# Two-layer transformer: self-attention, cross-attention to a context, gated feed-forward

A Trainium2 kernel in Tile, and a series of changes to it. Each change is traced through the code, then its result is given.

The kernel keeps each batch's residual in `xs` as four tiles of 128 tokens and runs two layers of self-attention, cross-attention and a gated feed-forward over it. Attention rounds in `main` put scores, maxima and value products in PSUM, while other work (norms, projections, context loads, output projections) waits in named deques that `steps` drains between rounds. A cost model, `Pace`, estimates when each of eight one-slot PSUM banks is free and picks the bank for the next tile; it affects choice, while the tile framework's semaphores keep reads after writes. Norms are computed token-major, transposed into `hT` with features on partitions, and consumed by the query, key, value and feed-forward matmuls. `project` and `ff_main` add their products back into `xs`, and the last layer stores `xs` tile by tile to `out`.

## The inputs

The reference program's inputs, by name, type and shape:

~~~text
x: float32 [4, 512, 320]
ctx_768: float32 [4, 1601, 192]
L0_xattn_n1_g: float32 [320]
L0_xattn_n1_b: float32 [320]
L0_xattn_q1: float32 [320, 320]
L0_xattn_k1: float32 [320, 320]
L0_xattn_v1: float32 [320, 320]
L0_xattn_o1_w: float32 [320, 320]
L0_xattn_o1_b: float32 [320]
L0_xattn_n2_g: float32 [320]
L0_xattn_n2_b: float32 [320]
L0_xattn_q2: float32 [320, 320]
L0_xattn_k2: float32 [192, 320]
L0_xattn_v2: float32 [192, 320]
L0_xattn_o2_w: float32 [320, 320]
L0_xattn_o2_b: float32 [320]
L0_xattn_n3_g: float32 [320]
L0_xattn_n3_b: float32 [320]
L0_xattn_ff_w1: float32 [320, 2560]
L0_xattn_ff_b1: float32 [2560]
L0_xattn_ff_w2: float32 [1280, 320]
L0_xattn_ff_b2: float32 [320]
L1_xattn_n1_g: float32 [320]
L1_xattn_n1_b: float32 [320]
L1_xattn_q1: float32 [320, 320]
L1_xattn_k1: float32 [320, 320]
L1_xattn_v1: float32 [320, 320]
L1_xattn_o1_w: float32 [320, 320]
L1_xattn_o1_b: float32 [320]
L1_xattn_n2_g: float32 [320]
L1_xattn_n2_b: float32 [320]
L1_xattn_q2: float32 [320, 320]
L1_xattn_k2: float32 [192, 320]
L1_xattn_v2: float32 [192, 320]
L1_xattn_o2_w: float32 [320, 320]
L1_xattn_o2_b: float32 [320]
L1_xattn_n3_g: float32 [320]
L1_xattn_n3_b: float32 [320]
L1_xattn_ff_w1: float32 [320, 2560]
L1_xattn_ff_b1: float32 [2560]
L1_xattn_ff_w2: float32 [1280, 320]
L1_xattn_ff_b2: float32 [320]
~~~

## The kernel

This version passes the check below. Parts that the changes do not touch are left out, as marked.

~~~python
from collections import deque
from contextlib import ExitStack
import concourse.bass as bass
import concourse.tile as tile
from concourse import mybir
from concourse.masks import make_identity
from concourse._compat import with_exitstack
F32 = mybir.dt.float32
F32R = mybir.dt.float32r
I32 = mybir.dt.int32
AF = mybir.ActivationFunctionType
ALU = mybir.AluOpType
AX = mybir.AxisListType
PSUM = bass.MemoryType.PSUM
B, N, D = 4, 512, 320
S2, CTX = 1601, 192
H, DH = 20, 16
FF = 4 * D
L = 2
EPS = 1e-5
P = 128
NQ = N // P
W = N // 2
G, HG = 5, 4
GD = HG * DH
SLOT = 32
GT = GD // SLOT
VW = DH + 1
NC2 = (S2 + P - 1) // P
DK = [(0, 0, 112), (1, 112, 112), (2, 224, 96)]
CK = [(0, 0, 96), (1, 96, 96)]
KB = CTX // 32
QT = (NC2 - 1) * 32
TAIL = S2 - 4 * QT
PIECE = 140
HALF = (QT + 32) // 2
NHC = FF // P
AHEAD = 8
PARTS = [(0, 2 * HG), (2 * HG, H)]
FK = [(0, 0, P), (1, P, P)]
REST = D - 2 * P
NAMES = (
    "n1_g n1_b q1 k1 v1 o1_w o1_b n2_g n2_b q2 k2 v2 o2_w o2_b n3_g n3_b ff_w1 ff_b1 ff_w2 ff_b2"
).split()
class Pace:
    def __init__(self):
# ... lines 47 to 52 left out
        self.opens = {}
    def first(self):
        i = min(range(8), key=lambda i: self.free[i])
        assert self.free[i] < 1e8, self.bank_of
        return i
    def give(self, i, t):
        self.bank_of = {n: k for n, k in self.bank_of.items() if k != i}
        self.bank_of[t.tensor.name] = i
        self.opens[i] = self.free[i]
        self.free[i] = 1e9
    def unread(self, t):
        b = self.bank_of[t.tensor.name]
        self.free[b] = self.ready[b]
    def see(self, r):
        i = r.ins
        kind = type(i).__name__
        banks = {self.bank_of.get(x.bass_ap.tensor.name) for x in list(i.ins) + list(i.outs) if hasattr(x, "bass_ap")}
        banks.discard(None)
        sizes = []
        for x in list(i.outs) + list(i.ins):
            if hasattr(x, "bass_ap"):
                n = 1
                for _, k in list(x.ap)[1:]:
                    n *= k
                sizes.append(n)
        if kind == "InstMatmult":
            (b,) = banks
            mode = tuple(i.tile_size or (P, P))
            if mode != self.mode:
                self.at["PE"] = max([self.at["PE"], *self.tiles.values()]) + 0.25
                self.tiles, self.mode = {}, mode
            pos = tuple(i.tile_position or (0, 0))
            self.at["PE"] = max(self.at["PE"], self.opens.get(b, 0.0) + 0.1)
            one = i.ins[0].dtype == F32R
            cost = max(sizes[0] * (1 if one else 4) / 2280, 0.06)
            self.tiles[pos] = max(self.tiles.get(pos, 0.0), self.at["PE"]) + cost
            self.ready[b] = self.tiles[pos]
            return r
        eng = "ACT" if "Activat" in str(i.engine) else "DVE"
        n = max(sizes)
        cost, more, late = (0.112 + n / 1400, 0.16, 0.1) if eng == "ACT" else (0.065 + n / 960, 0.16, 0.17)
        if eng == "DVE" and not banks:
            cost = 0.13 + n / 5900 if "Transpose" in kind else 0.18 + n / 960
        start = max([self.at[eng]] + [self.ready[b] + late for b in banks])
        self.at[eng] = start + cost
        for b in banks:
            self.free[b] = start + cost + more
        return r
# ... lines 101 to 108 left out
def kernel_body(ctx: ExitStack, tc: tile.TileContext, x, context, ws, out):
    nc = tc.nc
    dma = nc.sync.dma_start
    const = ctx.enter_context(tc.tile_pool(name="const", bufs=1))
    wpool = ctx.enter_context(tc.tile_pool(name="weights", bufs=1))
    one = ctx.enter_context(tc.tile_pool(name="one", bufs=1))
    two = ctx.enter_context(tc.tile_pool(name="two", bufs=2))
    three = ctx.enter_context(tc.tile_pool(name="three", bufs=3))
    dram = ctx.enter_context(tc.tile_pool(name="dram", bufs=1, space=bass.MemoryType.DRAM))
    ps = ctx.enter_context(tc.tile_pool(name="ps", bufs=1, space=PSUM))
    pace_of = Pace()
    see = pace_of.see
    def bank(name, shape=(P, 512)):
        i = pace_of.first()
        t = ps.tile(list(shape), F32, tag=f"bank{i}", name=name)
        pace_of.give(i, t)
        return t
    ctx.enter_context(tc.manual_schedule())
    ident = const.tile([P, P], F32, name="ident")
    make_identity(nc, ident)
    mvs = [const.tile([P, 6, 2], F32, name=f"mv{i}") for i in range(2)]
    for mv in mvs:
        nc.gpsimd.memset(mv[:, NQ:], 1.0)
    columns_of = const.tile([P, NC2 * H * VW + SLOT - VW], F32, name="vals")
    nc.gpsimd.memset(columns_of, 1.0)
    vals = columns_of[:, : NC2 * H * VW].rearrange("p (c h w) -> p c h w", h=H, w=VW)
    nmax = [const.tile([P, (HG + 1) * NQ], F32, name=f"nmax{i}") for i in range(2)]
    for nm in nmax:
        nc.gpsimd.memset(nm[:, HG * NQ :], 0.0)
    kbuf = [const.tile([P, 4 * QT + P], F32, name=f"kT{i}") for i in range(4)]
    qbuf = [const.tile([P, 2, 2, N // 2], F32, name=f"q{i}") for i in range(5)]
    mrows = [const.tile([P, N], F32, name=f"m{i}") for i in range(2)]
    for m in mrows:
        nc.gpsimd.memset(m, 0.0)
    units_of = const.tile([P, P], F32, name="units")
# ... lines 144 to 147 left out
    xrows = [const.tile([P, NQ * D + W3 - D], F32, name=f"x{b}") for b in range(B)]
# ... lines 149 to 154 left out
        def part(t):
            dma(out=xs[b][:, t], in_=src[:, t])
            loaded[b] = clock["round"] if t == NQ - 1 else 1 << 30
        return [lambda t=t: part(t) for t in range(NQ)]
    wself = wpool.tile([P, 9 * D], F32, name="wself")
    wq1, wk1, wv1 = (wself[:, i * 3 * D : (i + 1) * 3 * D].rearrange("p (k d) -> p k d", d=D) for i in range(3))
    wo = wpool.tile([P, 3, D], F32, name="wo")
    w1 = wpool.tile([P, 2, 2 * FF], F32, name="w1")
# ... lines 163 to 167 left out
    w1r = wpool.tile([P, FF], F32, name="w1r")
    w2 = wpool.tile([P, NHC, D], F32, name="w2")
# ... lines 170 to 177 left out
    own = const.tile([P, 7, N], F32, name="pr")
# ... lines 179 to 185 left out
    def half_place():
        these = outs[at_place["kind"]]
        these.rotate(1)
        return these[0]
    def place():
        these = places[at_place["kind"]]
        at_place["i"] = (at_place["i"] + 1) % len(these)
        return these[at_place["i"]]
    b1 = wpool.tile([P, 2 * NHC], F32, name="b1")
    brow = [wpool.tile([P, D], F32, name=f"brow{i}") for i in range(2)]
    lng = [wpool.tile([P, 3], F32, name=f"lng{i}") for i in range(3)]
    lnb = [wpool.tile([P, 3], F32, name=f"lnb{i}") for i in range(3)]
    loads = deque()
    def now(fs):
        for f in fs:
            f()
    def load_rows(t, w, chunks):
        return [lambda k=k, at=at, n=n: dma(out=t[:n, k, :], in_=w[at : at + n, :]) for k, at, n in chunks]
    def load_columns(t, v, chunks):
        with nc.allow_non_contiguous_dma(reason="a vector's elements go to partitions"):
            for k, at, n in chunks:
                dma(out=t[:n, k : k + 1], in_=v[at : at + n].rearrange("(p o) -> p o", o=1))
    def load_row(t, v):
        dma(out=t, in_=v.rearrange("(o d) -> o d", o=1).to_broadcast([P, D]))
    def load_bias(l, i):
        if i > 2:
            l, i = l + 1, i - 3
        if l < L:
            load_row(brow[(3 * l + i) % 2], ws[l][("o1_b", "o2_b", "ff_b2")[i]])
# ... lines 215 to 220 left out
    def load_self(l):
        return [lambda: load_norm(l, 0)] + [
            f for t, n in ((wq1, "q1"), (wk1, "k1"), (wv1, "v1")) for f in load_rows(t, ws[l][n], DK)
        ]
    def load_out(l, name):
        return load_rows(wo, ws[l][name], DK)
    def load_cross(l):
        def quarter(t, n, i):
            dma(out=t[i * 32 : (i + 1) * 32], in_=ws[l][n].rearrange("(k p) d -> p k d", p=32))
# ... lines 230 to 236 left out
        def small():
            load_norm(l, 2)
            with nc.allow_non_contiguous_dma(reason="a vector's elements go to partitions"):
                dma(out=b1, in_=ws[l]["ff_b1"].rearrange("(c p) -> p c", p=P))
# ... lines 241 to 311 left out
    ALIKE = ("project", "early", "proj", "values")
    LIGHT = 0.01
    stage = [0] * B
    start = {"on": True}
    def step_bank(shape, name):
        return bank(name, shape)
    def warm(n):
        ps = step_bank([P, 512], "wps")
        for _ in range(n):
            see(nc.tensor.matmul(ps[:, : 4 * P], lhsT=ident, rhs=fill, start=True, stop=True))
        pace_of.unread(ps)
    def yes():
        return True
    def add(chain, cost, f, due, ready=yes, soon=yes):
        chains[chain].append((cost if isinstance(cost, tuple) else (cost,), due, ready, soon, f))
    def late_by(n):
        if clock["tiles"] is None or sum(chains[n][0][0]) < 0.1:
            return 0
        return 0 if (n in ALIKE) == clock["tiles"] else 3
    def pick(heavy=True):
        heads = [
            (q[0][1] + late_by(n), n)
            for n, q in chains.items()
            if q and (heavy or sum(q[0][0]) < 0.1) and q[0][2]() and q[0][3]() and (q[0][0][0] != LIGHT or clock["lights"] > 0 and (clock["beside"] or q[0][1] <= clock["round"] + 0))
        ]
        return min(heads)[1] if heads else None
    def run(chain):
        costs, _, ready, _, f = chains[chain].popleft()
        assert ready(), chain
        f()
        clock["credit"] -= sum(costs)
# ... lines 343 to 354 left out
    def next_cost():
        name = pick()
        return None if name is None else sum(chains[name][0][0])
    def tick():
        clock["round"] += 1
        clock["credit"] = max(-2.0, min(4.0, clock["credit"] + pace()))
    def steps(beside, lights=1):
        tick()
        clock["lights"], clock["slots"] = lights, 4
        clock["tiles"] = True if beside is None else None
        done = 0
        clock["beside"] = beside is not None
        heavy = True
        while True:
            name = pick(heavy)
            if name is None:
                break
            cost = sum(chains[name][0][0])
            if cost >= 0.1:
                share = (2.2, 1.1) if beside else (9.0, 9.0) if beside is False else (0.5, 0.75, 1.5)
                least = cost * share[done] if done < len(share) else 3.0
                if clock["credit"] < (3.0 if beside is False else least):
                    if beside is not None:
                        break
                    heavy = False
                    continue
                done += 1
                clock["beside"] = True
                if clock["tiles"] is not None:
                    clock["tiles"] = name in ALIKE
            run(name)
            if cost == LIGHT:
                clock["lights"] -= 1
            clock["slots"] -= name == "slots"
        clock["tiles"] = None
        clock["beside"] = True
    def until(test, name):
        while not test():
            assert chains[name], name
            run(name)
    def guess_root(var, a=None):
        a, h, y = (
            a if i == 0 and a is not None else two.tile([P, 3, 3], F32, tag=f"root{i}", name=f"root{i}")[:, :, :2]
            for i in range(3)
        )
        z = two.tile([P, 6], F32, tag="root3", name="root3").rearrange("p (a b) -> p a b", b=2)
        if var is not None:
            see(nc.vector.tensor_scalar(a, var, EPS, None, ALU.add))
        see(nc.vector.tensor_scalar(
            z.bitcast(I32), a.bitcast(I32), 1, None, ALU.logical_shift_right
        ))
        see(nc.vector.tensor_scalar(y.bitcast(I32), z.bitcast(I32), -1, 0x5F3759DF, ALU.mult, ALU.add))
        eng = nc.vector if start["on"] else nc.gpsimd
        eng.tensor_scalar(h, a, -0.5, None, ALU.mult)
        return h, y, z
    def better_root(h, y, z):
        eng = nc.vector if start["on"] else nc.gpsimd
        eng.tensor_tensor(z, y, y, ALU.mult)
        eng.tensor_tensor(z, z, h, ALU.mult)
        if start["on"]:
            eng.scalar_tensor_tensor(y, z, 1.5, y, ALU.add, ALU.mult)
            return
        eng.tensor_scalar(z, z, 1.5, None, ALU.add)
        eng.tensor_tensor(y, y, z, ALU.mult)
    hn_used = []
    readers = []
    def may_overwrite():
        return len(readers) < 2 or readers[-2]()
    def add_norm(l, b, i, put, done, due):
        xb = xs[b]
        s = {}
        def stats(t):
            if t == 0:
                hn_used.append(b)
                mvs.reverse()
                s["mv"] = mvs[0]
            if t == 0:
                s["plain"] = start["on"]
            if s["plain"]:
                st = three.tile([P, 6], F32, tag="st6", name="st6")
                see(nc.vector.bn_stats(st, xb[:, t, :]))
                see(nc.vector.bn_aggr(s["mv"][:, t, :], st))
                return
            if t == 0:
                s["st"] = two.tile([P, NQ, 6], F32, tag="st24", name="st24")
            see(nc.vector.bn_stats(s["st"][:, t, :], xb[:, t, :]))
        def join():
            s["round"] = -1
            if s["plain"]:
                return
            st, mv = s["st"], s["mv"]
            apart = two.tile([P, NQ], F32, tag="apart", name="apart")
            mean, var = mv[:, :NQ, 0], mv[:, :NQ, 1]
            nc.gpsimd.tensor_tensor(apart, st[:, :, 1], st[:, :, 4], ALU.subtract)
            nc.gpsimd.tensor_tensor(mean, st[:, :, 1], st[:, :, 4], ALU.add)
            nc.gpsimd.tensor_tensor(var, st[:, :, 2], st[:, :, 5], ALU.add)
            nc.gpsimd.tensor_tensor(apart, apart, apart, ALU.mult)
            nc.gpsimd.tensor_scalar(mean, mean, 0.5, None, ALU.mult)
            nc.gpsimd.tensor_scalar(apart, apart, 0.25, None, ALU.mult)
            nc.gpsimd.tensor_scalar(var, var, 1.0 / D, None, ALU.mult)
            nc.gpsimd.tensor_tensor(var, var, apart, ALU.add)
            s["a"] = two.tile([P, 3, 3], F32, tag="root0", name="root0")[:, :, :2]
            nc.gpsimd.tensor_scalar(s["a"], mv[:, :, 1], EPS, None, ALU.add)
            s["round"] = clock["round"]
        def root(step):
            if step == 0:
                s["root"] = guess_root(s["mv"][:, :, 1]) if s["plain"] else guess_root(None, s["a"])
                s["rstd"] = [s["root"][1][:, t // 2, t % 2 : t % 2 + 1] for t in range(NQ)]
            for _ in range(step + 1):
                better_root(*s["root"])
            s["round"] = clock["round"]
        def normalise(t):
            if t == 0:
                s["hn"] = one.tile([P, NQ, D + REST], F32, tag="hn", name="hn")
                s["apart"] = i < 2 and not start["on"]
            if i < 2 and not start["on"]:
                apart = s["hn"][:, t, : 3 * (W3 // 3 + 1)].rearrange("p (k n) -> p k n", k=3)[:, :, : W3 // 3]
                nc.gpsimd.tensor_scalar(
                    apart, xrows[b][:, t * D : t * D + W3],
                    s["mv"][:, t, 0:1], s["rstd"][t], ALU.subtract, ALU.mult,
                )
                s["round"] = clock["round"]
                return
            for to, at, n in ((0, 0, D), (D, D - REST, REST))[: 1 + i // 2]:
                see(nc.vector.tensor_scalar(
                    s["hn"][:, t, to : to + n], xb[:, t, at : at + n],
                    s["mv"][:, t, 0:1], s["rstd"][t], ALU.subtract, ALU.mult,
                ))
            s["round"] = clock["round"]
        def turn(k, at, n):
            if k == 0:
                s["hT"] = two.tile([P, 3, N], F32, tag="hT", name="hT")
                readers.append(done)
            ps = step_bank([P, N], "hps")
            n += REST if n == REST else 0
            for t in range(NQ):
                to = at + (k if s["apart"] else 0)
                see(nc.tensor.transpose(ps[:n, t * P : (t + 1) * P], s["hn"][:, t, to : to + n], ident))
            if start["on"] and k == 1:
                see(nc.vector.tensor_scalar(
                    s["hT"][:n, k, :], ps[:n, :],
                    lng[i][:n, k : k + 1], lnb[i][:n, k : k + 1], ALU.mult, ALU.add,
                ))
            else:
                see(nc.scalar.activation(
                    s["hT"][:n, k, :], ps[:n, :], AF.Identity,
                    bias=lnb[i][:n, k : k + 1], scale=lng[i][:n, k : k + 1],
                ))
            for t in () if start["on"] else ((0,), (1,), (2, 3))[k]:
                nc.gpsimd.tensor_tensor(xb[:, t, :], xb[:, t, :], brow[(3 * l + i) % 2], ALU.add)
            if k == 2:
                hn_used.pop()
                put(s["hT"])
        for t in range(NQ):
            add(
                "norm", LIGHT, lambda t=t: stats(t), due - 28 + t,
                (lambda: stage[b] == 3 * l + i and not hn_used and b in loaded) if t == 0 else yes,
                (lambda: b == 0 or clock["round"] >= loaded[b] + 5) if t == 0 else yes,
            )
        add("norm", 0.0, join, due - 24)
        for step in range(2):
            add(
                "norm", 0.0 if step else LIGHT, lambda step=step: root(step), due - 24 + step, yes,
                lambda: clock["round"] > s["round"],
            )
        for t in range(NQ):
            add(
                "norm", LIGHT, lambda t=t: normalise(t), due - 19 + t, yes,
                (lambda: clock["round"] >= s["round"] + 1) if t == 0 else yes,
            )
        for k, at, n in (DK if i < 2 else FK + [(2, 2 * P, REST)]):
            add(
                "norm", 0.58, lambda k=k, at=at, n=n: turn(k, at, n), due - 6 + 2 * k,
                may_overwrite if k == 0 else yes, lambda: clock["round"] >= s["round"] + 1,
            )
    CGRP = [(c0, min(2, NC2 - c0)) for c0 in range(0, NC2, 2)]
    ctx_in = {}
    def load_context(b, i):
        c0, n = CGRP[i]
        t = ctx_room[i % 2]
        rows = min(S2, (c0 + n) * P) - c0 * P
        full = rows // P
        if full:
            dma(
                out=t[:, :full, :],
                in_=context[b, c0 * P : (c0 + full) * P, :].rearrange("(c p) d -> p c d", p=P),
            )
        if rows % P:
            see(nc.vector.memset(t[rows % P // SLOT * SLOT :, full, :], 0.0))
            dma(out=t[: rows % P, full, :], in_=context[b, (c0 + full) * P : S2, :])
        ctx_in[b, i] = t, clock["round"]
    saved = [dram.tile([P, KB, QT + 32], F32, name=f"ctxT{b}") for b in range(B)]
    saved_tail = [dram.tile([CK[0][2], 2, TAIL], F32, name=f"tail{b}") for b in range(B)]
    outs_of = [dram.tile([G, P, N], F32, name=f"outs{b}") for b in range(B)]
    one_over = [dram.tile([H, N], F32, name=f"over{b}") for b in range(B)]
    def add_context(l, b, put, due, free):
        s = {}
        def tiles():
            s["cT"] = one.tile([P, KB, QT + 32], F32, tag="ctxT", name="ctxT")
            s["tail"] = one.tile([CK[0][2], 2, TAIL], F32, tag="tail", name="tail")
        def later(n):
            return lambda: clock["round"] >= s["round"] + n
        def load(k):
            if k == 0:
                tiles()
                dma(out=s["tail"], in_=saved_tail[b])
            dma(out=s["cT"][:, k : k + 2, :], in_=saved[b][:, k : k + 2, :])
            s["round"] = clock["round"]
        def save(k):
            dma(out=saved[b][:, k, :], in_=s["cT"][:, k, :])
            s["round"] = clock["round"]
        if l:
            for k in range(0, KB, 2):
                add("context", 0.0, lambda k=k: load(k), due - 14 + k, free if k == 0 else yes, later(2) if k else yes)
            add("context", 0.0, lambda: put(s), due - 2, yes, later(4))
            return
        def turn(i):
            if i == 0:
                tiles()
            c0, n = CGRP[i]
            t, _ = ctx_in.pop((b, i))
            for c in range(n):
                at = (c0 + c) * 32
                see(nc.vector.transpose(s["cT"][:, :, at : at + 32], t[:, c, :]))
            if i + 2 < len(CGRP):
                load_context(b, i + 2)
            if i + 1 == len(CGRP):
                s["last"] = t
        def tail():
            ps = step_bank([P, 2, P], "cps")
            for k, at, w in CK:
                see(nc.tensor.transpose(ps[:w, k, :TAIL], s["last"][:TAIL, 0, at : at + w], ident[:TAIL, :TAIL]))
            w = CK[0][2]
            see(nc.scalar.copy(s["tail"], ps[:w, :, :TAIL]))
            s["round"] = clock["round"]
            put(s)
        for i in range(len(CGRP)):
            add(
                "context", LIGHT, lambda i=i: turn(i), due - 2 * (len(CGRP) - i), free if i == 0 else yes,
                lambda i=i: clock["round"] >= ctx_in[b, i][1] + 4,
            )
        add("context", 0.3, tail, due)
        add("context", 0.0, lambda: dma(out=saved_tail[b], in_=s["tail"]), due, yes, later(2))
        for k in range(KB):
            add("context", 0.0, lambda k=k: save(k), due, yes, later(2))
    def lead(u):
        if u.i == 0:
            return 0
        return units[u.i - (AHEAD - 1 if u.early else 2 if u.m == 0 else 1)].start
    def tiles_of(n):
        return [(f, min(SLOT, n - f)) for f in range(0, n, SLOT)]
    held = {"open": 0}
    def split(x, high):
        eng = nc.vector if start["on"] else nc.gpsimd
        eng.tensor_scalar(high.bitcast(F32R), x, 1.0, None, ALU.mult)
        eng.tensor_tensor(x, x, high, ALU.subtract)
    def rows_of(t, s):
        return t.rearrange("(r s) n -> s r n", s=2)[s]
# ... lines 613 to 615 left out
    def room(kind):
        n = asked[kind] - 2
        return n < 0 or len(sent[kind]) > n and clock["round"] >= sent[kind][n] + 3
    def empty(kind, left):
        while len(groups[kind]) > left:
            g = groups[kind].popleft()
            while g:
                g.popleft()()
    def stages(kind="stage"):
# ... lines 625 to 631 left out
        else:
            t = two.tile([P, 2, N // 2], F32, tag="stage", name="stage")
# ... lines 634 to 637 left out
        def last():
            done()
            sent[kind].append(clock["round"])
            for u in us:
                setattr(u, name, -9 if start["on"] else clock["round"])
# ... lines 643 to 650 left out
    def ready_at(r):
        return lambda: clock["slots"] > 0 and clock["round"] >= r
# ... lines 653 to 671 left out
            def free():
                return last is None or last.made["kv" if last.cross else "k"] == G and last.vmade[1] == last.nch
            if u.cross and not u.early:
                add_context(u.l, u.b, lambda s: u.own.update(kv=s["cT"], tail=s["tail"]), keys_due - 3 * apart - 2, free)
            def hold_context():
                until(lambda: "kv" in u.own, "context")
                u.kvT = u.own["kv"]
# ... lines 679 to 791 left out
        def unread():
            return u.n < 4 or u.early or attn[u.n - 4].scored == attn[u.n - 4].nch
        def free():
            return all(v.other is None or v.other.scored == v.other.nch for v in mates or [u])
# ... lines 796 to 814 left out
        def values(i, c):
            h0, h1 = PARTS[i]
            w = (h1 - h0) * DH
            ps = step_bank([P, 512], "vps")
            r = TAIL if u.cross else P
            source = u.own["tail"] if u.cross else u.kvT
            at = 0 if u.cross else c * P
            for k, _, n in tail_k:
                for f, m in tiles_of(r):
                    see(nc.tensor.matmul(
                        ps[f : f + m, :w],
                        lhsT=source[:n, k, at + f : at + f + m],
                        rhs=wv[:n, k, h0 * DH : h1 * DH],
                        start=(k == 0),
                        stop=(k == len(tail_k) - 1),
                    ))
            see(nc.scalar.copy(vals[:r, c, h0:h1, 0:DH], ps[:r, :w].rearrange("p (h d) -> p h d", d=DH)))
            u.vmade[i] += 1
# ... lines 833 to 854 left out
            def free(c, user=user):
                return u.kvT is not None and (user is None or user.valued > min(c, user.nch - 1))
# ... lines 857 to 866 left out
    def max_pairs(u):
# ... lines 868 to 872 left out
        u.pm = two.tile([P, NQ, HG, ns], F32, tag="pm", name="pm") if ns > 1 else None
# ... lines 874 to 891 left out
            def reduce():
                for j, ps in zip(heads, pss):
                    see(nc.vector.tensor_reduce(to[:, j : j + 1], ps, AX.X, ALU.max, negate=(ns == 1)))
            keys = slice(u.k0 + s * 512, u.k0 + (s + 1) * 512)
            return passes(heads, pss, t, keys), reduce
        def rest_two(heads):
# ... lines 898 to 906 left out
            def reduce():
                for j, ps in zip(heads, pss):
                    see(nc.vector.tensor_reduce(
                        u.pm[:, :, j, full], ps[:, : NQ * w].rearrange("p (t w) -> p t w", w=w), AX.X, ALU.max
                    ))
# ... lines 912 to 916 left out
        if rest:
            for q, heads in zip(pairs, ((2, 3), (0, 1))):
                q.append([lambda heads=heads: rest_two(heads)])
        return pairs
    def max_reduce(u):
        if u.pm is not None:
            see(nc.vector.tensor_reduce(
                u.nm.rearrange("p (j t) -> p t j", t=NQ), u.pm, AX.X, ALU.max, negate=True
            ))
    def max_end(u):
        room = two.tile([P, SLOT + 2 * NQ], F32, tag="nm2", name="nm2")
        both = room[:, :SLOT]
        turned = two.tile([P, SLOT], F32, tag="turned", name="turned")
        high, low = (both.rearrange("p (j e t) -> p e j t", j=HG, e=2)[:, e] for e in range(2))
        nm = u.nm.rearrange("p (j t) -> p j t", t=NQ)
        apart = room.rearrange("p (j e t) -> p e j t", j=HG + 1, e=2)[:, 0]
        see(nc.vector.tensor_scalar(apart.bitcast(F32R), u.nmax, 1.0, None, ALU.mult))
        see(nc.vector.tensor_tensor(low, nm, high, ALU.subtract))
        see(nc.vector.transpose(turned, both))
        to = u.mrow.rearrange("(n s) (t i r) -> s i n t r", s=DH, t=NQ, r=SLOT)[0]
        for i in range(P // SLOT):
            queue = (nc.sync, nc.scalar)[i % 2] if start["on"] else nc.sync
            queue.dma_start(out=to[i], in_=turned[i * SLOT : (i + 1) * SLOT, :])
    def add_finish(u):
        now = clock["round"]
        def turn():
            dma(out=outs_of[u.b][u.g], in_=u.o)
            if u.g == G - 1:
                divide()
        def divide():
            s = {"round": clock["round"]}
            room = one.tile([P, N], F32, tag="oturn", name="oturn")
            w = N // 4
            rows = outs_of[u.b].rearrange("g (j s) n -> (g j) s n", s=SLOT)
            def then(n, f, cost=0.0, ready=yes):
                def g():
                    f()
                    s["round"] = clock["round"]
                add("over", cost, g, now - 20, ready, lambda: clock["round"] >= s["round"] + n)
            def load(k, at, n):
                if k == 0:
                    held["open"] += 1
                    s["aT"] = one.tile([P, 3, N], F32, tag="aT", name="aT")
                dma(out=s["aT"][:n, k, :], in_=rows[at // DH : (at + n) // DH, :DH, :])
            def times(k, n):
                nc.gpsimd.tensor_tensor(s["aT"][:n, k, :], s["aT"][:n, k, :], room[:n], ALU.mult)
            def spread(k, at, n):
                dma(
                    out=room[:n],
                    in_=one_over[u.b][at // DH : (at + n) // DH].rearrange("h (o n) -> h o n", o=1).to_broadcast(
# ... lines 967 to 969 left out
            each = one_over[u.b].rearrange("h (q w) -> (h q) w", w=w)
            then(3, lambda: dma(out=room[: 4 * H, :w], in_=rows[:, DH, :].rearrange("h (q w) -> h q w", w=w)))
            for k, at, n in DK:
                then(1, lambda k=k, at=at, n=n: load(k, at, n), 0.0, (lambda: not held["open"]) if k == 0 else yes)
                if k == 0:
                    then(2, lambda: see(nc.vector.reciprocal(room[: 4 * H, :w], room[: 4 * H, :w])), LIGHT)
                    then(1, lambda: dma(out=each, in_=room[: 4 * H, :w]))
            for k, at, n in DK:
                then(3 if k == 0 else 1, lambda k=k, at=at, n=n: spread(k, at, n))
                then(2, lambda k=k, n=n: times(k, n))
            then(1, lambda: end(s["aT"]))
        def project(aT, t, part):
            cols = slice(part * D // 2, (part + 1) * D // 2)
            ps = step_bank([P, 512], "ops")
            for k, at, n in DK:
                for f, m in tiles_of(P):
                    see(nc.tensor.matmul(
                        ps[f : f + m, : D // 2],
                        lhsT=aT[:n, k, t * P + f : t * P + f + m],
                        rhs=wo[:n, k, cols],
                        start=(k == 0),
                        stop=(k == 2),
                    ))
            see(nc.vector.tensor_tensor(xs[u.b][:, t, cols], ps[:, : D // 2], xs[u.b][:, t, cols], ALU.add))
        def end(aT):
            now = clock["round"]
            for t in range(NQ):
                for part in range(2):
                    add(
                        "project", (0.317,) * 3, lambda t=t, part=part: project(aT, t, part),
                        now + 6 + u.nch * t + u.nch // 2 * part, yes, lambda: clock["round"] >= now + 3,
                    )
            add("project", 0.0, done, now + 6 + u.nch * NQ)
        def done():
            held["open"] -= 1
            after(u)
        add("divide", 0.0, turn, now - 20, yes, lambda: clock["round"] >= now + 3)
    late = []
    def flush():
        for f in late:
            f()
        late.clear()
    def round_of(scores, maxima, turn=False):
        todo = [f() for f in scores] + [f() for f in maxima]
        order = []
        for k, (passes, _) in enumerate(todo):
            at = 2 if turn and k >= len(scores) else 0
            for f in passes:
                order.append((at, k, len(order), f))
                at += 1 if len(passes) == 8 or len(passes) == 5 and f is not passes[-1] else 2
        for *_, f in sorted(order, key=lambda x: x[:3]):
            f()
        for _, then in todo:
            then()
    def main(u, give, nxt):
        pr = {}
        if at_place["kind"] != u.kind:
            at_place.update(kind=u.kind, i=min(at_place["i"], len(mine) - 1))
        def score(n, j):
            h, cs = u.parts[n]
            r = min(P, u.nkeys - cs[0] * P)
            rows = slice(j * SLOT, (j + 1) * SLOT)
            st = bank("st")
            if h is None:
                rhs = [u.q[rows, :, e] for e in range(2)]
                less = u.mrow[rows, :]
                to = [st[:r, :]]
                whole = st[:r, :]
            else:
                rhs = [u.q[rows, h, e] for e in range(2)]
                less = u.mrow[rows, h * W : (h + 1) * W].rearrange("p (o n) -> p o n", o=1).to_broadcast([SLOT, 2, W])
                to = [st[:r, i * W : (i + 1) * W] for i in range(2)]
                whole = st[:r, :].rearrange("p (o n) -> p o n", o=2)
            def product(e, i):
                at = u.k0 + u.cols[cs[i]]
                see(nc.tensor.matmul(
                    to[i], lhsT=u.kT[rows, at : at + r].bitcast(F32R), rhs=rhs[e].bitcast(F32R), start=(e == 0 and i == 0), stop=False
                ))
            def less_maximum():
                see(nc.tensor.matmul(
                    whole,
                    lhsT=units_of[rows, :r].bitcast(F32R),
                    rhs=less.bitcast(F32R),
                    start=False,
                    stop=True,
                ))
            def exponential():
                p = place()
                see(nc.scalar.activation(p[:r], st[:r], AF.Exp))
                pr[n, j] = p
            return [lambda e=e, i=i: product(e, i) for e in range(2) for i in range(len(cs))] + [less_maximum], exponential
        last = nxt is None or nxt.kind == "ff"
        def values(n):
            h, cs = u.parts[n]
            if u.g in (0, 2):
                until(lambda: units[u.i - u.g].vmade[u.g // 2] > cs[-1], "values")
            ps = bank("av")
            r = min(P, u.nkeys - cs[0] * P)
            w = N if h is None else W
            at = 0 if h is None else h * W
            for i, c in enumerate(cs):
                for j in range(HG):
                    head = (c * H + u.g * HG + j) * VW
                    see(nc.tensor.matmul(
                        ps[j * SLOT : (j + 1) * SLOT, :w],
                        lhsT=columns_of[:r, head : head + SLOT],
                        rhs=pr[n, j][:r, i * W : i * W + w],
                        start=(i == 0),
                        stop=(i == len(cs) - 1),
                    ))
            for j in range(HG):
                del pr[n, j]
            if h != 0:
                u.valued = cs[-1] + 1
            if n == 0:
                u.o = three.tile([P, N], F32, tag="o", name="o")
            to, ps = u.o[:, at : at + w], ps[:, :w]
            if cs[0] == 0:
                see((nc.vector.tensor_copy if last else nc.scalar.copy)(to, ps))
            elif last:
                see(nc.vector.tensor_tensor(to, ps, to, ALU.add))
            else:
                vo = place() if h is None else half_place()
                see(nc.scalar.copy(vo, ps))
                nc.gpsimd.tensor_tensor(to, to, vo, ALU.add)
            if n == len(u.parts) - 1:
                add_finish(u)
        for c in range(u.nch):
            extra = []
            if last:
                round_of([lambda j=j: score(c, j) for j in range(HG)], [])
                tick()
            else:
                for odd in range(2):
                    if odd:
                        tick()
                    pair, rounds = give(2 * c + odd)
                    extra += rounds
                    round_of([lambda j=j: score(c, j) for j in ((2, 3) if odd else (0, 1))], pair, odd)
            u.scored = c + 1
            if extra:
                round_of([], extra[0])
            flush()
            late.append(lambda c=c: values(c))
            steps(None, 1 if extra or c == u.nch - 1 else 2)
            for i, e in enumerate(extra[1:]):
                if i and next_cost() is not None:
                    run(pick())
                round_of([], e)
            if not last and c == u.nch - 3:
                max_reduce(nxt)
                max_end(nxt)
            if loads:
                loads.popleft()()
    ff_read = []
    norms = deque(u for u in units if u.g == 0)
    def add_norms(i):
        while norms and norms[0].i <= i + (1 if norms[0].kind == "ff" else AHEAD + 1 if norms[0].early else 6):
            u = norms.popleft()
            if u.kind == "ff":
                add_norm(u.l, u.b, 2, lambda t, u=u: setattr(u, "hT", t), lambda u=u: u in ff_read, u.start - 4)
            else:
                def done(u=u):
                    return u.made["q"] == G and (u.cross or u.made["k"] == G and u.vmade[1] == u.nch)
                due = lead(u) - 10
                add_norm(u.l, u.b, int(u.cross), lambda t, u=u: u.own.update(h=t), done, due)
    def ff_main(u, give, nxt):
        done = 0
        def beside(room, n):
            nonlocal done
            if room:
                for extra in give(done, True)[1]:
                    round_of([], extra)
            done += n
            if done == u.steps - 1 and nxt is not None and nxt.kind != "ff":
                max_reduce(nxt)
                max_end(nxt)
            steps(True)
            for _ in range(n - 1):
                steps(False)
        hc = one.tile([P, 5, N], F32, tag="ctxT", name="hid")
        hid = [hc[:, i, :] for i in range(5)]
        def full(c, pss, ahead):
            for i, ps in enumerate(pss):
                for k, at, n in FK:
                    see(nc.tensor.matmul(
                        ps,
                        lhsT=w1[:, k, i * FF + c * P : i * FF + (c + 1) * P],
                        rhs=u.hT[:, k, :],
                        start=ahead and k == 0,
                        stop=not ahead and k == 1,
                    ))
        def rests(c, pss, ahead):
            for e in range(2):
                for i, ps in enumerate(pss[e]):
                    rows = slice(i * REST, (i + 1) * REST)
                    see(nc.tensor.matmul(
                        ps,
                        lhsT=w1r[rows, (c + e) * P : (c + e + 1) * P],
                        rhs=u.hT[rows, 2, :],
                        start=ahead,
                        stop=not ahead,
                    ))
        def gate(c, pss):
            gl = mine[5 + c % 2]
            see(nc.scalar.activation(gl, pss[1], AF.Gelu, bias=b1[:, NHC + c : NHC + c + 1]))
            if c >= len(hid):
                hid.append(mine[c - 5])
            see(nc.vector.scalar_tensor_tensor(hid[c], pss[0], b1[:, c : c + 1], gl, ALU.add, ALU.mult))
        def banks():
            return [[bank("fps"), bank("fps")] for e in range(2)]
        pss = None
        for c in range(0, NHC, 2):
            ahead = pss is not None
            if not ahead:
                beside(True, 2)
                pss = banks()
            for e in range(2):
                if e or ahead:
                    beside(ahead and not e, 2)
                full(c + e, pss[e], not ahead)
# ... lines 1191 to 1196 left out
            for e in range(2):
                gate(c + e, these[e])
        ff_read.append(u)
        for t in range(NQ):
            ps = bank("yps")
            for c in range(NHC):
                see(nc.tensor.matmul(
                    ps[:, :D],
                    lhsT=hid[c][:, t * P : (t + 1) * P],
# ... lines 1206 to 1208 left out
                ))
            see(nc.vector.tensor_tensor(xs[u.b][:, t, :], ps[:, :D], xs[u.b][:, t, :], ALU.add))
            if u.l == L - 1:
                dma(out=out[u.b, t * P : (t + 1) * P, :], in_=xs[u.b][:, t, :])
            beside(True, 1)
        after(u)
    EARLY = 7
    def before(u):
        if u.kind == "cross" and u.g == 1 and u.b + 1 < B or u.kind == "self" and u.m == EARLY - 2:
            b = u.b + 1 if u.cross else 0
            if u.l == 0:
# ... lines 1220 to 1225 left out
        if u.kind == "self" and u.m == EARLY:
            add_context(u.l, 0, lambda s: units[u.i - u.m + B * G].own.update(kv=s["cT"], tail=s["tail"]), u.start + 36, yes)
    def after(u):
        stage[u.b] += 1
# ... lines 1230 to 1239 left out
    def left(v):
        return sum(map(len, v.pairs))
    def at_hand(v):
        return not (v.qwhen is None or v.kwhen is None) and clock["round"] >= max(v.qwhen, v.kwhen) + 3
    def at_once(v):
        chain = "early" if v.early else "proj"
# ... lines 1246 to 1349 left out
_INS = ["x", "ctx_768"] + [f"L{l}_xattn_{n}" for l in range(L) for n in NAMES]
def kernel(**inputs):
# ... lines 1352 to 1358 left out
    for name in _INS:
        a = _np.ascontiguousarray(inputs[name])
        arrays[f"in_{name}_dram"] = a
        args[name] = nc.dram_tensor(
            f"in_{name}_dram", a.shape, _mybir.dt.from_np(a.dtype), kind="ExternalInput"
        ).ap()
    y = nc.dram_tensor("out_0_dram", (B, N, D), F32, kind="ExternalOutput").ap()
# ... lines 1366 to 1371 left out
~~~

## The check

Each version is built for the chip and then run in the instruction-level simulator with its race detector on. The run must end, and the outputs must be finite and agree with the reference within bounds. A version can fail by a data race (a PSUM bank conflict among them), a semaphore race, a deadlock, NaN or inf, wrong values, a read of memory that it has not written, or a refusal by the build. The simulator fills memory that was never written with NaN and refuses most reads of bytes that still belong to an earlier tile. Tile gives a tile its slot at its first write; tiles of one tag take their slots in the order in which the code first writes them, while other ready work may be reordered; a deadlock over slots is found when the kernel is built.

## Change 1, to the kernel above

~~~diff
--- before.py
+++ after.py
@@ -469,10 +469,10 @@
                 s["apart"] = i < 2 and not start["on"]
             if i < 2 and not start["on"]:
                 apart = s["hn"][:, t, : 3 * (W3 // 3 + 1)].rearrange("p (k n) -> p k n", k=3)[:, :, : W3 // 3]
-                nc.gpsimd.tensor_scalar(
+                see(nc.vector.tensor_scalar(
                     apart, xrows[b][:, t * D : t * D + W3],
                     s["mv"][:, t, 0:1], s["rstd"][t], ALU.subtract, ALU.mult,
-                )
+                ))
                 s["round"] = clock["round"]
                 return
             for to, at, n in ((0, 0, D), (D, D - REST, REST))[: 1 + i // 2]:
@@ -1111,7 +1111,7 @@
                 round_of([], extra[0])
             flush()
             late.append(lambda c=c: values(c))
-            steps(None, 1 if extra or c == u.nch - 1 else 2)
+            steps(None, 1 if extra or c == u.nch - 1 else 3)
             for i, e in enumerate(extra[1:]):
                 if i and next_cost() is not None:
                     run(pick())
~~~

The post-start `normalise` branch for self and cross norms moves from `nc.gpsimd` to `nc.vector`, reported through `see`, and `steps` may run three light items instead of two. Two things are to be checked: whether every read of `mvs`, `rstd` and `hn` still follows its write with three lights per round, and whether the re-paced `bank` choices leave the in-order engines without a circular wait.

`add_norm` appends four `stats`, one `join`, two `root`, four `normalise` and three `turn` items to the one `norm` deque, and `run` takes them with `chains[chain].popleft()`. The second argument of `steps` sets only how many `LIGHT` items may leave in that call. Each `normalise` item is thus emitted after the GpSimd instructions that write `mv` and `y`, and the tile framework makes the vector instruction wait for them. `hn` has one slot: `hn_used.pop()` runs at `k == 2`, and the next norm's first item requires `not hn_used`, so the last transpose reading `hn` precedes the next first write.

`give` sets `self.free[i] = 1e9`. In the printed code only `unread`, or `see` on a non-matmul instruction touching that bank, makes it finite again, and `first` asserts a value under `1e8`. The moved `tensor_scalar` touches no bank, so it advances only `self.at["DVE"]`. `turn` emits its four transposes and the one reader of `hps` inside a single item. Whichever bank `first` picks, the earlier tile's reader already stands earlier in the code, so the slot wait points backwards and closes no circle.

Verdict: it passes the check.

Result: the version passed the check.

## Change 2, to the kernel above

~~~diff
--- before.py
+++ after.py
@@ -463,34 +463,64 @@
             for _ in range(step + 1):
                 better_root(*s["root"])
             s["round"] = clock["round"]
+        first = l == b == i == 0
+        groups_of = DK if i < 2 else FK + [(2, 2 * P, REST)]
         def normalise(t):
             if t == 0:
-                s["hn"] = one.tile([P, NQ, D + REST], F32, tag="hn", name="hn")
-                s["apart"] = i < 2 and not start["on"]
-            if i < 2 and not start["on"]:
-                apart = s["hn"][:, t, : 3 * (W3 // 3 + 1)].rearrange("p (k n) -> p k n", k=3)[:, :, : W3 // 3]
-                nc.gpsimd.tensor_scalar(
-                    apart, xrows[b][:, t * D : t * D + W3],
-                    s["mv"][:, t, 0:1], s["rstd"][t], ALU.subtract, ALU.mult,
+                s["turned"] = one.tile([P, 11 * NQ * SLOT], F32, tag="hn", name="hn")
+            if first:
+                to = s["turned"][:, t * D : (t + 1) * D]
+            else:
+                s["row"] = one.tile([P, D], F32, tag="row", name="row")
+                to = s["row"]
+            see(nc.vector.tensor_scalar(
+                to, xb[:, t, :], s["mv"][:, t, 0:1], s["rstd"][t], ALU.subtract, ALU.mult,
+            ))
+            s["round"] = clock["round"]
+        def turn_squares(t):
+            blocks = s["turned"].rearrange("p (b t r) -> p b t r", t=NQ, r=SLOT)
+            for k, at, n in groups_of:
+                nb = (n + SLOT - 1) // SLOT
+                see(nc.vector.transpose(
+                    blocks[:, 4 * k : 4 * k + nb, t, :],
+                    s["row"][:, at : at + nb * SLOT].rearrange("p (b r) -> p b r", r=SLOT),
+                ))
+            nc.gpsimd.tensor_tensor(xb[:, t, :], xb[:, t, :], brow[(3 * l + i) % 2], ALU.add)
+            s["round"] = clock["round"]
+        def send(j):
+            if j == 0:
+                s["hT"] = two.tile([P, 3, N], F32, tag="hT", name="hT")
+                readers.append(done)
+            blocks = s["turned"].rearrange("p (b w) -> p b w", w=P)
+            nk = [k for k, _, n in groups_of if n > j * SLOT]
+            for a in range(P // SLOT):
+                rows = slice(a * SLOT, (a + 1) * SLOT)
+                dma(
+                    out=s["hT"][j * SLOT : (j + 1) * SLOT, : len(nk), a * P : (a + 1) * P],
+                    in_=blocks[rows, j : j + 4 * len(nk) - 3 : 4, :],
                 )
-                s["round"] = clock["round"]
-                return
-            for to, at, n in ((0, 0, D), (D, D - REST, REST))[: 1 + i // 2]:
-                see(nc.vector.tensor_scalar(
-                    s["hn"][:, t, to : to + n], xb[:, t, at : at + n],
-                    s["mv"][:, t, 0:1], s["rstd"][t], ALU.subtract, ALU.mult,
-                ))
+                if i == 2 and j < 2:
+                    dma(
+                        out=s["hT"][REST + j * SLOT : REST + (j + 1) * SLOT, 2, a * P : (a + 1) * P],
+                        in_=blocks[rows, 8 + j, :],
+                    )
             s["round"] = clock["round"]
+        def scale(k, n):
+            n += REST if n == REST else 0
+            hT = s["hT"][:n, k, :]
+            see(nc.scalar.activation(hT, hT, AF.Identity, bias=lnb[i][:n, k : k + 1], scale=lng[i][:n, k : k + 1]))
+            if k == 2:
+                hn_used.pop()
+                put(s["hT"])
         def turn(k, at, n):
             if k == 0:
                 s["hT"] = two.tile([P, 3, N], F32, tag="hT", name="hT")
                 readers.append(done)
             ps = step_bank([P, N], "hps")
-            n += REST if n == REST else 0
+            tokens = ps.rearrange("p (a t r) -> p t a r", t=NQ, r=SLOT)
             for t in range(NQ):
-                to = at + (k if s["apart"] else 0)
-                see(nc.tensor.transpose(ps[:n, t * P : (t + 1) * P], s["hn"][:, t, to : to + n], ident))
-            if start["on"] and k == 1:
+                see(nc.tensor.transpose(tokens[:n, t], s["turned"][:, t * D + at : t * D + at + n], ident))
+            if k == 1:
                 see(nc.vector.tensor_scalar(
                     s["hT"][:n, k, :], ps[:n, :],
                     lng[i][:n, k : k + 1], lnb[i][:n, k : k + 1], ALU.mult, ALU.add,
@@ -500,8 +530,6 @@
                     s["hT"][:n, k, :], ps[:n, :], AF.Identity,
                     bias=lnb[i][:n, k : k + 1], scale=lng[i][:n, k : k + 1],
                 ))
-            for t in () if start["on"] else ((0,), (1,), (2, 3))[k]:
-                nc.gpsimd.tensor_tensor(xb[:, t, :], xb[:, t, :], brow[(3 * l + i) % 2], ALU.add)
             if k == 2:
                 hn_used.pop()
                 put(s["hT"])
@@ -519,13 +547,24 @@
             )
         for t in range(NQ):
             add(
-                "norm", LIGHT, lambda t=t: normalise(t), due - 19 + t, yes,
+                "norm", LIGHT, lambda t=t: normalise(t), due - 20 + t, yes,
                 (lambda: clock["round"] >= s["round"] + 1) if t == 0 else yes,
             )
-        for k, at, n in (DK if i < 2 else FK + [(2, 2 * P, REST)]):
+            if not first:
+                add("norm", LIGHT, lambda t=t: turn_squares(t), due - 20 + t)
+        if first:
+            for k, at, n in groups_of:
+                add("norm", 0.58, lambda k=k, at=at, n=n: turn(k, at, n), due - 6 + 2 * k)
+            return
+        for j in range(4):
             add(
-                "norm", 0.58, lambda k=k, at=at, n=n: turn(k, at, n), due - 6 + 2 * k,
-                may_overwrite if k == 0 else yes, lambda: clock["round"] >= s["round"] + 1,
+                "norm", 0.0, lambda j=j: send(j), due - 15 + j, may_overwrite if j == 0 else yes,
+                lambda: clock["round"] >= s["round"] + 1,
+            )
+        for k, at, n in groups_of:
+            add(
+                "norm", LIGHT, lambda k=k, n=n: scale(k, n), due - 6 + 2 * k, yes,
+                lambda: clock["round"] >= s["round"] + 4,
             )
     CGRP = [(c0, min(2, NC2 - c0)) for c0 in range(0, NC2, 2)]
     ctx_in = {}
@@ -985,7 +1024,7 @@
                 for f, m in tiles_of(P):
                     see(nc.tensor.matmul(
                         ps[f : f + m, : D // 2],
-                        lhsT=aT[:n, k, t * P + f : t * P + f + m],
+                        lhsT=aT[:n, k, NQ * f + t * SLOT : NQ * f + t * SLOT + m],
                         rhs=wo[:n, k, cols],
                         start=(k == 0),
                         stop=(k == 2),
@@ -1111,7 +1150,7 @@
                 round_of([], extra[0])
             flush()
             late.append(lambda c=c: values(c))
-            steps(None, 1 if extra or c == u.nch - 1 else 2)
+            steps(None, 1 if extra or c == u.nch - 1 else 3)
             for i, e in enumerate(extra[1:]):
                 if i and next_cost() is not None:
                     run(pick())
~~~

Norms other than the first are transposed by 32×32 vector transposes and DMAs into `hT`, whose columns take block-major token order, and `project` slices `aT` to suit. Two things are to be checked: whether the column order `ff_main` takes from `hT` matches the tokens of `xs[u.b][:, t, :]` at `yps`, and whether every residual gets its `brow` exactly once.

`turn_squares` puts the token at partition 32a + r of tile t into partition block a, columns 32t + r, of each feature block. `send` writes those 128 columns to `a * P : (a + 1) * P` for every `i`, so `hT` column 128a + 32t + r holds that token. `project` slices `NQ * f + t * SLOT`, which is 128a + 32t, and agrees.

`ff_main` does not. `full` and `rests` take `rhs=u.hT[:, k, :]` and `rhs=u.hT[rows, 2, :]` straight, and `gate` keeps the columns. `lhsT=hid[c][:, t * P : (t + 1) * P]` then selects columns 128t + 32q + r, which are tile q, partition 32t + r. Row 32q + r of `yps` is added to `xs[u.b][:, t, :]`, tile t, partition 32q + r. The two match only for q = t, so 12 of 16 blocks of 32 tokens receive another token's feed-forward output.

`turn_squares` adds `brow` once for each of four `t`, after `normalise(t)` has read `xb[:, t, :]`, and the loop in `turn` is gone, so these norms add no second copy. The token order alone corrupts the residual.

Verdict: it gives wrong values.

Result: the version gave wrong values.

~~~text
output 0 (4, 512, 320): relative error 7.052e-01 (under 2e-2 is asked for); farthest at (2, 118, 109): -1.876469373703003 for 6.6170334815979
~~~

## Change 3, on top of change 1

~~~diff
--- before.py
+++ after.py
@@ -463,34 +463,66 @@
             for _ in range(step + 1):
                 better_root(*s["root"])
             s["round"] = clock["round"]
+        first = l == b == i == 0
+        groups_of = DK if i < 2 else FK + [(2, 2 * P, REST)]
         def normalise(t):
             if t == 0:
-                s["hn"] = one.tile([P, NQ, D + REST], F32, tag="hn", name="hn")
-                s["apart"] = i < 2 and not start["on"]
-            if i < 2 and not start["on"]:
-                apart = s["hn"][:, t, : 3 * (W3 // 3 + 1)].rearrange("p (k n) -> p k n", k=3)[:, :, : W3 // 3]
-                see(nc.vector.tensor_scalar(
-                    apart, xrows[b][:, t * D : t * D + W3],
-                    s["mv"][:, t, 0:1], s["rstd"][t], ALU.subtract, ALU.mult,
+                s["turned"] = one.tile([P, 11 * NQ * SLOT], F32, tag="hn", name="hn")
+            if first:
+                to = s["turned"][:, t * D : (t + 1) * D]
+            else:
+                s["row"] = one.tile([P, D], F32, tag="row", name="row")
+                to = s["row"]
+            see(nc.vector.tensor_scalar(
+                to, xb[:, t, :], s["mv"][:, t, 0:1], s["rstd"][t], ALU.subtract, ALU.mult,
+            ))
+            s["round"] = clock["round"]
+        def turn_squares(t):
+            blocks = s["turned"].rearrange("p (b t r) -> p b t r", t=NQ, r=SLOT)
+            for k, at, n in groups_of:
+                nb = (n + SLOT - 1) // SLOT
+                see(nc.vector.transpose(
+                    blocks[:, 4 * k : 4 * k + nb, t, :],
+                    s["row"][:, at : at + nb * SLOT].rearrange("p (b r) -> p b r", r=SLOT),
                 ))
-                s["round"] = clock["round"]
-                return
-            for to, at, n in ((0, 0, D), (D, D - REST, REST))[: 1 + i // 2]:
-                see(nc.vector.tensor_scalar(
-                    s["hn"][:, t, to : to + n], xb[:, t, at : at + n],
-                    s["mv"][:, t, 0:1], s["rstd"][t], ALU.subtract, ALU.mult,
-                ))
+            nc.gpsimd.tensor_tensor(xb[:, t, :], xb[:, t, :], brow[(3 * l + i) % 2], ALU.add)
             s["round"] = clock["round"]
+        def send(j):
+            if j == 0:
+                s["hT"] = two.tile([P, 3, N], F32, tag="hT", name="hT")
+                readers.append(done)
+            nk = sum(n > j * SLOT for _, _, n in groups_of)
+            for a in range(P // SLOT):
+                rows = slice(a * SLOT, (a + 1) * SLOT)
+                to = slice(j * SLOT, (j + 1) * SLOT)
+                if i < 2:
+                    blocks = s["turned"].rearrange("p (b w) -> p b w", w=P)
+                    dma(out=s["hT"][to, :nk, a * P : (a + 1) * P], in_=blocks[rows, j : j + 4 * nk - 3 : 4, :])
+                    continue
+                blocks = s["turned"].rearrange("p (b t r) -> p b t r", t=NQ, r=SLOT)
+                there = s["hT"].rearrange("p k (t a r) -> p k t a r", t=NQ, r=SLOT)
+                for k in range(nk):
+                    dma(out=there[to, k, :, a, :], in_=blocks[rows, 4 * k + j])
+                if j < 2:
+                    to = slice(REST + j * SLOT, REST + (j + 1) * SLOT)
+                    dma(out=there[to, 2, :, a, :], in_=blocks[rows, 8 + j])
+            s["round"] = clock["round"]
+        def scale(k, n):
+            n += REST if n == REST else 0
+            hT = s["hT"][:n, k, :]
+            see(nc.scalar.activation(hT, hT, AF.Identity, bias=lnb[i][:n, k : k + 1], scale=lng[i][:n, k : k + 1]))
+            if k == 2:
+                hn_used.pop()
+                put(s["hT"])
         def turn(k, at, n):
             if k == 0:
                 s["hT"] = two.tile([P, 3, N], F32, tag="hT", name="hT")
                 readers.append(done)
             ps = step_bank([P, N], "hps")
-            n += REST if n == REST else 0
+            tokens = ps.rearrange("p (a t r) -> p t a r", t=NQ, r=SLOT)
             for t in range(NQ):
-                to = at + (k if s["apart"] else 0)
-                see(nc.tensor.transpose(ps[:n, t * P : (t + 1) * P], s["hn"][:, t, to : to + n], ident))
-            if start["on"] and k == 1:
+                see(nc.tensor.transpose(tokens[:n, t], s["turned"][:, t * D + at : t * D + at + n], ident))
+            if k == 1:
                 see(nc.vector.tensor_scalar(
                     s["hT"][:n, k, :], ps[:n, :],
                     lng[i][:n, k : k + 1], lnb[i][:n, k : k + 1], ALU.mult, ALU.add,
@@ -500,8 +532,6 @@
                     s["hT"][:n, k, :], ps[:n, :], AF.Identity,
                     bias=lnb[i][:n, k : k + 1], scale=lng[i][:n, k : k + 1],
                 ))
-            for t in () if start["on"] else ((0,), (1,), (2, 3))[k]:
-                nc.gpsimd.tensor_tensor(xb[:, t, :], xb[:, t, :], brow[(3 * l + i) % 2], ALU.add)
             if k == 2:
                 hn_used.pop()
                 put(s["hT"])
@@ -519,13 +549,24 @@
             )
         for t in range(NQ):
             add(
-                "norm", LIGHT, lambda t=t: normalise(t), due - 19 + t, yes,
+                "norm", LIGHT, lambda t=t: normalise(t), due - 20 + t, yes,
                 (lambda: clock["round"] >= s["round"] + 1) if t == 0 else yes,
             )
-        for k, at, n in (DK if i < 2 else FK + [(2, 2 * P, REST)]):
+            if not first:
+                add("norm", LIGHT, lambda t=t: turn_squares(t), due - 20 + t)
+        if first:
+            for k, at, n in groups_of:
+                add("norm", 0.58, lambda k=k, at=at, n=n: turn(k, at, n), due - 6 + 2 * k)
+            return
+        for j in range(4):
             add(
-                "norm", 0.58, lambda k=k, at=at, n=n: turn(k, at, n), due - 6 + 2 * k,
-                may_overwrite if k == 0 else yes, lambda: clock["round"] >= s["round"] + 1,
+                "norm", 0.0, lambda j=j: send(j), due - 15 + j, may_overwrite if j == 0 else yes,
+                lambda: clock["round"] >= s["round"] + 1,
+            )
+        for k, at, n in groups_of:
+            add(
+                "norm", LIGHT, lambda k=k, n=n: scale(k, n), due - 6 + 2 * k, yes,
+                lambda: clock["round"] >= s["round"] + 4,
             )
     CGRP = [(c0, min(2, NC2 - c0)) for c0 in range(0, NC2, 2)]
     ctx_in = {}
@@ -985,7 +1026,7 @@
                 for f, m in tiles_of(P):
                     see(nc.tensor.matmul(
                         ps[f : f + m, : D // 2],
-                        lhsT=aT[:n, k, t * P + f : t * P + f + m],
+                        lhsT=aT[:n, k, NQ * f + t * SLOT : NQ * f + t * SLOT + m],
                         rhs=wo[:n, k, cols],
                         start=(k == 0),
                         stop=(k == 2),
~~~

Norms other than the first go through vector transposes and DMAs; attention norms give `hT` block-major columns, the feed-forward norm token-tile order, and `project` slices `aT` to suit. Two things are to be checked: whether each `hT` column order matches the slices in `project` and `ff_main`, and whether the `send` DMAs fill every `hT` row that `scale` and the matmuls read.

`send` for `i < 2` writes block a's 128 columns, ordered (t, r), to `a * P : (a + 1) * P`, so column 128a + 32t + r is tile t, partition 32a + r. The first norm's `tokens` view writes the same order. Self-attention keys and values come from the same columns, and a softmax sum ignores their order. `project` reads `NQ * f + t * SLOT`; with f = 32a this is 128a + 32t, and its output rows are f to f + 31 of tile t. For `i == 2`, `there[to, k, :, a, :]` gives column 128t + 32a + r, which `hid[c][:, t * P : (t + 1) * P]` takes as tile t.

`nk` for `DK` is 3, 3, 3, 2 over j, so k = 0 and 1 receive rows 0–127 and k = 2 rows 0–95; `scale` reads 112, 112 and 96. The feed-forward counts are 3, 3, 2, 2: k = 2 receives rows 0–63, and the `REST + j * SLOT` copies supply 64–127, all 128 that `scale` reads. `turn_squares` fills 4, 4 and 3 blocks (2 for the feed-forward) beforehand, so every source block is written.

Verdict: it passes the check.

Result: the version passed the check.

## Change 4, on top of change 3

~~~diff
--- before.py
+++ after.py
@@ -1026,7 +1026,7 @@
                 for f, m in tiles_of(P):
                     see(nc.tensor.matmul(
                         ps[f : f + m, : D // 2],
-                        lhsT=aT[:n, k, NQ * f + t * SLOT : NQ * f + t * SLOT + m],
+                        lhsT=aT[:n, k, t * P + f : t * P + f + m],
                         rhs=wo[:n, k, cols],
                         start=(k == 0),
                         stop=(k == 2),
~~~

The `lhsT` slice of `aT` in `project` returns to columns `t * P + f` onward, while the norms stay as they are. Two things are to be checked: whether the column order that `aT` inherits from `hT` through the queries and `outs_of` is token-tile order, and whether output rows `f : f + m` of `ps` hold the tokens of those partitions in `xs[u.b][:, t, cols]`.

`send` for `i < 2` stores the token of tile t, partition 32a + r, in `hT` column 128a + 32t + r, and the first norm's `tokens` view does the same. The kernel above pairs token-tile `hT` with `t * P + f` correctly, so the query path keeps column order, and these lines are untouched. In `main`, score columns follow `u.q`, `values` keeps them in `u.o`, and `load` copies all 512 columns of `outs_of` into `aT`. `aT` is therefore block-major.

`project` now takes columns `t * P + f` to `t * P + f + 31`, that is a = t and tile f / 32: the tokens at partitions 32t + r of tile f / 32. Their products land in `ps[f : f + m, : D // 2]` and are added to `xs[u.b][:, t, cols]`, whose rows f + r are tile t. With t = 0 and f = 32, tile 1's partitions 0–31 are added to tile 0's partitions 32–63. The two sides agree only when f = 32t, which is 4 of 16 blocks. The other 12 receive another token's attention output in every layer.

Verdict: it gives wrong values.

Result: the version gave wrong values.

~~~text
output 0 (4, 512, 320): relative error 3.917e-01 (under 2e-2 is asked for); farthest at (2, 429, 43): -0.6805418133735657 for 4.848701000213623
~~~

## Change 5, to the kernel above

~~~diff
--- before.py
+++ after.py
@@ -1155,7 +1155,7 @@
                     see(nc.tensor.matmul(
                         ps,
                         lhsT=w1[:, k, i * FF + c * P : i * FF + (c + 1) * P],
-                        rhs=u.hT[:, k, :],
+                        rhs=u.hT[:, k, :].rearrange("p (a t r) -> p t a r", t=NQ, r=SLOT),
                         start=ahead and k == 0,
                         stop=not ahead and k == 1,
                     ))
@@ -1166,7 +1166,7 @@
                     see(nc.tensor.matmul(
                         ps,
                         lhsT=w1r[rows, (c + e) * P : (c + e + 1) * P],
-                        rhs=u.hT[rows, 2, :],
+                        rhs=u.hT[rows, 2, :].rearrange("p (a t r) -> p t a r", t=NQ, r=SLOT),
                         start=ahead,
                         stop=not ahead,
                     ))
~~~

The matmuls in `full` and `rests` now read `u.hT` through a view that exchanges the tile and block parts of the column index. Two things are to be checked: whether `turn` leaves the feed-forward `hT` in the block-major order that view assumes, so that `hid` columns `t * P` onward are tile `t`, and whether the three-free-dimension `rhs` fits the flat `ps`.

`turn` writes `ps[:n, t * P : (t + 1) * P]` from `s["hn"][:, t, to : to + n]`, for every `i`, and copies `ps` flat into `hT`. The feed-forward `hT` is therefore in token-tile order: column 128t + p is tile t, partition p. The new view `"p (a t r) -> p t a r"` puts source column 128a + 32t + r at position 128t + 32a + r. In this `hT` that source column is tile a, partition 32t + r.

`gate` works column by column, so `hid` keeps the order. `lhsT=hid[c][:, t * P : (t + 1) * P]` makes row 32a + r of `yps` the output for tile a, partition 32t + r, and the addition puts it in `xs[u.b][:, t, :]`, tile t, partition 32a + r. Only a = t agrees, 4 of 16 blocks of 32 tokens; position 32 in tile 0 takes tile 1, partition 0.

The view has 4 × 4 × 32 = 512 elements per partition against 512 columns in `ps`, one bank and the moving-operand limit on the Trainium skill's page "TensorE: Matmul & The Clock Gate". The shape fits; twelve blocks of every feed-forward residual are wrong.

Verdict: it gives wrong values.

Result: the version gave wrong values.

~~~text
output 0 (4, 512, 320): relative error 7.052e-01 (under 2e-2 is asked for); farthest at (2, 118, 109): -1.8764690160751343 for 6.617032527923584
~~~

## Change 6, to the kernel above

~~~diff
--- before.py
+++ after.py
@@ -500,8 +500,6 @@
                     s["hT"][:n, k, :], ps[:n, :], AF.Identity,
                     bias=lnb[i][:n, k : k + 1], scale=lng[i][:n, k : k + 1],
                 ))
-            for t in () if start["on"] else ((0,), (1,), (2, 3))[k]:
-                nc.gpsimd.tensor_tensor(xb[:, t, :], xb[:, t, :], brow[(3 * l + i) % 2], ALU.add)
             if k == 2:
                 hn_used.pop()
                 put(s["hT"])
~~~

The GpSimd additions of `brow` into `xb`, made inside `turn` once `start["on"]` is off, are removed. Two things are to be checked: whether every residual in `xs` still receives its `o1_b`, `o2_b` or `ff_b2` bias by another path, and whether later reads and writes of `xb` and `brow` stay correctly ordered without those instructions.

The removed loop takes t from `((0,), (1,), (2, 3))[k]`, so over k = 0, 1, 2 it adds `brow[(3 * l + i) % 2]` to each of the four tiles of `xb` once per norm. `load_bias` fills `brow` from `("o1_b", "o2_b", "ff_b2")[i]`. `project` adds only `ps[:, : D // 2]`, a product with `wo`, and the `yps` addition adds a matmul sum. The kernel above is correct with the removed term counted once, and adding a vector twice is not the same as adding it once, so no unchanged line supplies it for these norms.

A batch whose norms all run after the start loses 2 × 3 = 6 bias rows. Layer 1's `ff_b2` is missing directly from the `xs[u.b][:, t, :]` that is stored to `out`; the earlier ones also shift every later norm, score and gate.

`brow` and `xs` live in fixed one-slot tiles. Dropping the loop removes a reader of the first and a writer of the second, and the framework still orders the remaining loads, norm reads and residual additions. No wait that the remaining instructions need is lost; the arithmetic is short of its biases.

Verdict: it gives wrong values.

Result: the version gave wrong values.

~~~text
output 0 (4, 512, 320): relative error 1.946e-01 (under 2e-2 is asked for); farthest at (3, 245, 87): -1.0320018529891968 for -2.855959177017212
~~~
